# A change to a kernel

A Trainium2 kernel in raw Bass. Each change is traced through the code before it is run; then its result is given, and at the end why.

## The inputs

The reference program's inputs, by name, type and shape:

~~~text
L0_attn_hidden_states: float32 [2, 1024, 512]
L0_attn_qkv_w: float32 [12288, 512]
L0_attn_out_w: float32 [512, 4096]
L0_attn_gate_w: float32 [4096, 512]
L0_attn_norm_w: float32 [4096]
L0_ffn_gate_t: int32 [1792, 512]
L0_ffn_up_t: int32 [1792, 512]
L0_ffn_down_t: int32 [512, 1792]
L0_ffn_gate_s: float32 [1792]
L0_ffn_up_s: float32 [1792]
L0_ffn_down_s: float32 [512]
~~~

## The kernel

This version passes the check below. Parts that the changes do not touch are left out, as marked.

~~~python
from contextlib import ExitStack
import concourse.bass as bass
from concourse import mybir
from concourse.alu_op_type import AluOpType as ALU
P = 128
BATCH, SEQ, HID = 2, 1024, 512
TOK = BATCH * SEQ
HEADS, HD = 32, 128
FF = 1792
LN_EPS = 1e-5
RMS_EPS = 1e-5
SEG = 512
NSEG = TOK // SEG
HALVES = SEQ // SEG
# ... lines 15 to 19 left out
PAIRS = HEADS // 2
# ... lines 21 to 24 left out
B_11, T_2, T_3, B_21, T_1, B_22, T_4 = range(7)
# ... lines 26 to 28 left out
FACTORS = {1: (A_11, B_11), 2: (A_12, B_21), 3: (S_4, B_22), 4: (A_22, T_4),
           5: (S_1, T_1), 6: (S_2, T_2), 7: (S_3, T_3)}
# ... lines 31 to 33 left out
FG = FF // (2 * P)
# ... lines 35 to 37 left out
WIDTH_CHECKS = 3 * FF * HID // (P * HID)
CHECKS_PER_WINDOW = 3
CHECK_WINDOWS = WIDTH_CHECKS // CHECKS_PER_WINDOW
QUAD = 32
QUADS = P // QUAD
# ... lines 43 to 58 left out
def products_until(w, kind, i):
    order = FIRST_ORDER if isinstance(w, int) and w == 0 else ORDER
# ... lines 61 to 73 left out
def wait(eng, sem, value):
    if isinstance(value, int) and value <= 0:
        return
    eng.wait_ge(sem, value)
def sandwich_kernel(nc, x, w_attn, w_out, norm_w, tables, w_ints, ffn_scales, down_s, out):
    ctx = ExitStack()
    with ctx:
        def sem(name):
            return ctx.enter_context(nc.semaphore(name))
        def sb(name, shape, dt=F32, scope=ctx):
            return scope.enter_context(nc.sbuf_tensor(name, shape, dt))
# ... lines 85 to 95 left out
        tile_var = sb("tile_var", [P, 1])
        tile_stdev = sb("tile_stdev", [P, 1])
        tile_rstd = sb("tile_rstd", [P, 1])
        tile_shift = sb("tile_shift", [P, 1])
        rms_term = sb("rms_term", [P, TILES])
        block_max = sb("block_max", [P, CHECKS_PER_WINDOW])
        ints_max = sb("ints_max", [P, CHECKS_PER_WINDOW])
        part_max = sb("part_max", [P, 1])
        all_max = sb("all_max", [P, 1])
        wide = sb("wide", [P, 1], I32)
        nw = sb("nw", [P, 2])
        b_prev = sb("b_prev", [P, 2])
        fs_stage = sb("fs_stage", [P, 4])
        fs = sb("fs", [P, 4])
        def bank(name):
            return ctx.enter_context(nc.psum_tensor(name, [P, SEG], F32))
        proj = [bank(f"proj{b}") for b in range(4)]
        sc = [bank("sc0"), bank("sc1")]
        yp = [bank("yp0"), bank("yp1")]
        x_first_in = [sem(f"x_first_in{t}") for t in range(CH)]
        x_in = [None] + [sem(f"x_in{s}") for s in range(1, NSEG)]
        const_done, ln_own = sem("const_done"), sem("ln_own")
        var_ready, sd_ready, scale_ready = sem("var_ready"), sem("sd_ready"), sem("scale_ready")
        normed, xt_done = sem("normed"), sem("xt_done")
        plain_hi_done, plain_lo_done = sem("plain_hi_done"), sem("plain_lo_done")
        xf_done, t_done = sem("xf_done"), sem("t_done")
        block_hi_done = sem("block_hi_done")
        block_lo_dve, block_lo_pool = sem("block_lo_dve"), sem("block_lo_pool")
        stage_hi_done = sem("stage_hi_done")
        stage_lo_dve, stage_lo_pool = sem("stage_lo_dve"), sem("stage_lo_pool")
        stage_out = [sem(f"stage_out{j}") for j in range(3)]
        xb_in = [sem(f"xb_in{b}") for b in range(NB)]
        raw_in = [sem("raw_in0"), sem("raw_in1")]
        s_step = sem("s_step")
        whi_a_done, whi_s_done = sem("whi_a_done"), sem("whi_s_done")
        wlo_a_done, wlo_s_done = sem("wlo_a_done"), sem("wlo_s_done")
        ow_in, norm_in, ow_scaled = sem("ow_in"), sem("norm_in"), sem("ow_scaled")
        owhi_done, owlo_done = sem("owhi_done"), sem("owlo_done")
        table_in, b_kept = sem("table_in"), sem("b_kept")
        proj_done = sem("proj_done")
        s1_done, s2_done, s3_done = sem("s1_done"), sem("s2_done"), sem("s3_done")
        c22_done, c12_done, c21_done = sem("c22_done"), sem("c12_done"), sem("c21_done")
        silu_done, gate_done = sem("silu_done"), sem("gate_done")
# ... lines 139 to 145 stand in the diff
        ss_done, ghi_done, glo_done = sem("ss_done"), sem("ghi_done"), sem("glo_done")
        yproj_done, yacc_done = sem("yproj_done"), sem("yacc_done")
        attn_out = [sem("attn_out0"), sem("attn_out1")]
        tile_y_in, tile_x_in = sem("tile_y_in"), sem("tile_x_in")
        tile_added, tile_step = sem("tile_added"), sem("tile_step")
        tile_sd_ready, tile_normed = sem("tile_sd_ready"), sem("tile_normed")
        tile_turned, tile_hi_done, tile_lo_done = sem("tile_turned"), sem("tile_hi_done"), sem("tile_lo_done")
        tile_mid_out = sem("tile_mid_out")
        tile_hi_out, tile_lo_out = sem("tile_hi_out"), sem("tile_lo_out")
        check_in, block_done, max_done = sem("check_in"), sem("block_done"), sem("max_done")
        part_done, all_max_done, wide_ready = sem("part_done"), sem("all_max_done"), sem("wide_ready")
        ssum_done, rms_ready = sem("ssum_done"), sem("rms_ready")
        xres_in = [None, None, sem("xres_in2"), sem("xres_in3")]
        mid_in = sem("mid_in")
        x_t_in = [sem(f"x_t_in{s}") for s in range(HALVES)]
        mid_added = sem("mid_added")
        xhi_done, xlo_done = sem("xhi_done"), sem("xlo_done")
        ds_in, fraw_in, draw_in, fs_in = sem("ds_in"), sem("fraw_in"), sem("draw_in"), sem("fs_in")
        fs_ready = sem("fs_ready")
        fcv_done, dcv_done = sem("fcv_done"), sem("dcv_done")
        fhi_done, flo_done = sem("fhi_done"), sem("flo_done")
        dhi_done, dlo_done = sem("dhi_done"), sem("dlo_done")
        fproj_done, fsilu_done = sem("fproj_done"), sem("fsilu_done")
        hid_done, hhi_done, hlo_done = sem("hid_done"), sem("hhi_done"), sem("hlo_done")
        down_done, y2acc_done = sem("down_done"), sem("y2acc_done")
        final_done, y2_scaled = sem("final_done"), sem("y2_scaled")
        last_done, out_sent = sem("last_done"), sem("out_sent")
        two = ExitStack()
        xb = sb("xb", [P, NB, 2, RT, SEG], F32R, two)
        w_odd = sb("w_odd", [P, 2, NB, RT, P], F32R, two)
        raw = sb("raw", [P, 2, 4, RT, P], scope=two)
        w_even = sb("w_even", [P, 2, NB, RT, P], F32R, two)
        ws = sb("ws", [P, 4, RT, P], scope=two)
        k = sb("k", [P, 2, SEQ], scope=two)
        vf = sb("vf", [P, HALVES, QUADS, 2, CH, QUAD], scope=two)
        k_tok = sb("k_tok", [P, QUADS, 2, CH, QUAD], scope=two)
        tile_b = sb("tile_b", [P, HID], scope=two)
        v_tok = sb("v_tok", [P, QUADS, 2, CH, QUAD], scope=two)
        tile_a = sb("tile_a", [P, HID], scope=two)
        q = sb("q", [P, 2, SEQ], scope=two)
        pd = sb("pd", [P, HALVES, 2, CH, P], scope=two)
        kd = sb("kd", [P, HALVES, 2, CH, HD], scope=two)
        v = sb("v", [P, HALVES, CH, 2, HD], scope=two)
# ... lines 189 to 202 left out
        kt = pd[:, 0].rearrange("p h c n -> p (h c n)").rearrange("p (b h c d) -> p b h c d",
                                                                b=QUADS, h=2, c=CH)
        ow = v_tok[:, :, :, :, :].rearrange("p i h c d -> p (i h c d)").rearrange("p (h n) -> p h n", h=2)
# ... lines 206 to 238 left out
        ffn_ps = proj
        k_blocks = nc.dram_tensor("k_blocks", (HALVES, QUADS, QUAD, QUADS, 2 * CH * QUAD), F32).ap()
        v_blocks = nc.dram_tensor("v_blocks", (HALVES, QUADS, QUAD, QUADS, 2 * CH * QUAD), F32).ap()
        x_blocks = nc.dram_tensor("x_blocks", (NB, P, 2, RT, SEG), F32).ap()
        attn_first = nc.dram_tensor("attn_first", (BT, P, HID), F32).ap()
        mid_first = nc.dram_tensor("mid_first", (BT, P, HID), F32).ap()
        x_t_first = nc.dram_tensor("x_t_first", (BT, P, 2, HT, P), F32).ap()
        w_ffn = w_ints[0:GU_INTS].rearrange("(g p t u r f) -> g p t u r f", p=P, t=2, u=2, r=HT, f=P)
        w_down = w_ints[GU_INTS:].rearrange("(g p f n) -> g p f n", p=P, f=2, n=HID)
        w_blocks = w_ints.rearrange("(c p n) -> c p n", p=P, n=HID)
        x_tiles = x.rearrange("(s t p) h -> s p t h", t=CH, p=P)
        x_rows = x.rearrange("(t p) h -> t p h", p=P)
        out_tiles = out.rearrange("(s t p) h -> s p t h", t=CH, p=P)
        block = ctx.enter_context(nc.Block())
        def chunk(c):
            return slice(c * P, (c + 1) * P)
        def quad(b):
            return slice(b * QUAD, (b + 1) * QUAD)
        def half(s):
            return slice(s * SEG, (s + 1) * SEG)
        def tiles_of(s):
            return slice((s % 2) * CH, (s % 2 + 1) * CH)
        def chain(kind, j):
            return proj[(3 * kind + j) % 4]
        def blocks_view(kind, ap):
            return ap.rearrange("p (c b t) -> p c b t", c=CH, b=QUADS) if kind == VV else ap
        def projected(kind, out_block):
            h, s = OUT_AT[out_block]
            if kind == VV:
                return vf[:, s, :, h].rearrange("p b c t -> p c b t")
            return (k, q, None, g)[kind][:, h, half(s)]
        t_order = (T_1, T_2, T_3, T_4)
        norm_a = [NSEG + s for s in range(NSEG)]
        norm_b = [None, None, 2 * NSEG, 2 * NSEG + 1]
        norm_c = [2 * NSEG + 2 + s for s in range(NSEG)]
        def normed_count(number, t):
            return CH * number + t + 1
        def stages_out(eng):
            for j in range(3):
                eng.wait_ge(stage_out[j], 16 * ((2 * NB - j + 2) // 3))
        @block.sync
        def _(sp):
            def weights(w, kind, pair):
# ... lines 282 to 288 stand in the diff
                wait(sp, b_kept, n)
                wait(sp, qd_done, 4 * n)
                wait(sp, kd_done, 4 * n)
                sp.dma_start(table[:, :], tables[pair]).then_inc(table_in, 16)
            def k_write(n, s):
                sp.wait_ge(turned, 4 * n + 4 - 2 * s)
                sp.dma_start(k_blocks[s].rearrange("i t b n -> (i t) (b n)"),
                             kt.rearrange("p b h c d -> p (b h c d)")).then_inc(k_out, 16)
# ... lines 297 to 302 stand in the diff
            def v_write(n, s):
                sp.wait_ge(silu_done, silus_until(n, VV, OUT21 if s == 0 else OUT12))
                sp.dma_start(v_blocks[s].rearrange("i d b n -> (i d) (b n)"),
                             vf[:, s].rearrange("p b h c t -> p (b h c t)")).then_inc(v_out[s], 16)
            def v_read(n, s):
# ... lines 308 to 318 stand in the diff
            def stage_write(j):
                i, b = j // NB, j % NB
                if j % 2 == 0:
                    sp.wait_ge(stage_lo_dve, j // 2 + 1)
                else:
                    sp.wait_ge(stage_lo_pool, j // 2 + 1)
                sp.dma_start(x_blocks[b, :, :, i], stage[:, j % 3].bitcast(F32)).then_inc(stage_out[j % 3], 16)
            def ffn_activations(s, part, i):
                sp.wait_ge(proj_done, products_until(STEPS - 1, GG, i))
                sp.dma_start(x_t0[:, s, part].bitcast(F32).rearrange("p t h n -> p t (h n)"),
                             x_t_first[s * CH:(s + 1) * CH, :, part].rearrange("t p h n -> p t (h n)"))\
                    .then_inc(x_t_in[s], 16)
            def window(w, pair, next_weights=True, second_batch=False):
                a = w - 1
                weights(w, GG, pair)
                out_weights(a, pair - 1 if not isinstance(pair, int) else (pair - 1) % PAIRS)
                if next_weights:
                    weights(w + 1, KK, pair + 1 if not isinstance(pair, int) else (pair + 1) % PAIRS)
                k_write(w, 1)
                k_read(w, 1)
                k_write(w, 0)
                k_read(w, 0)
                if next_weights:
                    weights(w + 1, QQ, pair + 1 if not isinstance(pair, int) else (pair + 1) % PAIRS)
                v_write(w, 1)
                v_write(w, 0)
                if second_batch:
                    activations(B_11, 1)
                v_read(w, 0)
# ... lines 348 to 353 stand in the diff
                    sp.wait_ge(tile_hi_out, 16 * BT)
                    sp.wait_ge(tile_lo_out, 16 * BT)
                    ffn_activations(0, 0, 1)
                    ffn_activations(0, 1, 6)
                v_read(w, 1)
# ... lines 359 to 367 stand in the diff
                    activations(B_22, 3)
                    activations(T_4, 4)
            def first_window():
                for s in (2, 3):
                    sp.wait_ge(xt_done, BT)
                    sp.dma_start(y[:, tiles_of(s)], x_tiles[s]).then_inc(x_in[s], 16)
                weights(0, VV, 0)
                weights(0, GG, 0)
                weights(1, KK, 1)
                k_write(0, 1)
                k_read(0, 1)
                k_write(0, 0)
                for j in range(3):
                    stage_write(j)
                k_read(0, 0)
                weights(1, QQ, 1)
                stage_write(3)
                stage_write(4)
                v_write(0, 1)
                v_write(0, 0)
                stage_write(5)
                v_read(0, 0)
                weights(1, VV, 1)
                stage_write(6)
                v_read(0, 1)
                pair_table(1, 1)
                for j in range(NB, 2 * NB):
                    stage_write(j)
            for t in range(CH):
                sp.dma_start(y[:, t], x_tiles[0, :, t]).then_inc(x_first_in[t], 16)
            weights(0, KK, 0)
            sp.dma_start(y[:, tiles_of(1)], x_tiles[1]).then_inc(x_in[1], 16)
            weights(0, QQ, 0)
            pair_table(0, 0)
            first_window()
            window(1, 1)
            with sp.Fori(2, PAIRS - 1) as w:
                window(w, w)
            window(PAIRS - 1, PAIRS - 1, second_batch=True)
            window(PAIRS, 0)
            with sp.Fori(PAIRS + 1, STEPS - 1) as w:
                window(w, w - PAIRS)
            window(STEPS - 1, PAIRS - 1, next_weights=False)
# ... lines 411 to 425 left out
            sp.wait_ge(kd_done, 4 * STEPS)
# ... lines 427 to 453 left out
        def _(pool):
# ... lines 455 to 495 left out
            def add_squares(a, s, h, first=False):
                pool.wait_ge(sq_done, att_until(a, s, h))
                total = sumsq[:, half(s)]
                if first and h == 0:
# ... lines 500 to 511 left out
            def window(w, first=False, next_weights=True, rms_of=None, tile=None):
                a = w - 1
                combine_weights(w, VV)
                split_out_lo(a)
                split_lo_s(w, VV)
                split_lo_a(w, VV)
                gated_lo(a, 0, 0)
                gated_lo(a, 0, 1)
                if rms_of is not None:
                    pool.wait_ge(ssum_done, rms_of + 1)
                add_squares(a, 0, 0, first)
                add_squares(a, 0, 1)
                combine_weights(w, GG)
                query_decay(w, 0, 0)
                split_lo_s(w, GG)
                split_lo_a(w, GG)
                add_squares(a, 1, 0, first)
                if next_weights:
                    combine_weights(w + 1, KK)
                gated_lo(a, 1, 0)
                gated_lo(a, 1, 1)
                query_decay(w, 0, 1)
                add_squares(a, 1, 1)
                query_decay(w, 1, 0)
                query_decay(w, 1, 1)
                if tile is not None:
                    add_tile(tile)
                if next_weights:
                    split_lo_s(w + 1, KK)
                    split_lo_a(w + 1, KK)
                    combine_weights(w + 1, QQ)
                    split_lo_s(w + 1, QQ)
                    split_lo_a(w + 1, QQ)
            def block_lo(b, count):
                pool.wait_ge(block_hi_done, count)
                src = xf[:, 1, RT:HT] if b == B_22 else tt[:, (T_2, T_3, T_1, T_4).index(b)]
                pool.tensor_tensor(xb[:, b, 1], src, xb[:, b, 0].bitcast(F32),
                                   ALU.subtract).then_inc(block_lo_pool, 1)
            def stage_lo(j):
                b = j % NB
                if b in (B_11, B_21, B_22):
                    src = xf1[:, int(b == B_22), int(b != B_11)]
                else:
                    src = tt1[:, (T_2, T_3, T_1, T_4).index(b)]
# ... lines 556 to 558 left out
            def first_window():
                block_lo(T_1, 3)
# ... lines 561 to 628 left out
            window(1, first=True)
# ... lines 630 to 636 left out
            window(PAIRS + 1, first=True, rms_of=0, tile=0)
# ... lines 638 to 690 left out
        def _(act):
# ... lines 692 to 704 left out
            def plain_hi(t):
                act.wait_ge(xt_done, t + 1)
                act.activation(xb[:, B_11:B_21 + 1:B_21 - B_11, 0, :, chunk(t)],
# ... lines 708 to 716 left out
            def block_hi(b):
# ... lines 718 to 720 left out
                else:
                    act.wait_ge(t_done, t_order.index(b) + 1)
                    src = tt[:, (T_2, T_3, T_1, T_4).index(b)]
# ... lines 724 to 734 left out
            def stage_hi(j):
                i, b = j // NB, j % NB
                if b in (B_11, B_21, B_22):
                    act.wait_ge(xf_done, BT + 4 * (i + 1))
                    src = xf1[:, int(b == B_22), int(b != B_11)]
                else:
                    act.wait_ge(t_done, 4 * (i + 1) + t_order.index(b) + 1)
                    src = tt1[:, (T_2, T_3, T_1, T_4).index(b)]
                wait(act, stage_out[j % 3], 16 * (j // 3))
                act.activation(stage[:, j % 3, 0], src, ACT.Copy).then_inc(stage_hi_done, 1)
            def mate_product(w, kind, i):
                if kind >= VV:
                    act.wait_ge(proj_done, products_until(w, kind - 2, i))
                elif not (isinstance(w, int) and w == 0):
# ... lines 749 to 759 left out
            def split_out_hi(a):
                if isinstance(a, int) and a == 0:
# ... lines 762 to 793 left out
            def k_decay(n, s, h):
                if h == 0:
                    act.wait_ge(k_in, 16 * QUADS * (2 * n + 2 - s))
                    act.wait_ge(table_in, 16 * (n + 1))
                wait(act, contrib_done, att_until(n - 1, s, h))
                act.activation(kd[:, s, h].rearrange("p c (i d) -> p i c d", i=QUADS), k_tok[:, :, h],
                               ACT.Copy,
                               scale=table[:, TAB_K + h:TAB_K + h + 1]).then_inc(kd_done, 1)
# ... lines 802 to 816 left out
            def load_tile(i):
                if isinstance(i, int) and i == 0:
                    act.wait_ge(max_done, WIDTH_CHECKS + 1)
# ... lines 820 to 854 left out
            def window(w, next_weights=True, checks=None, first_done=False, finish=None, begin=None,
                       into_ffn=False):
                a = w - 1
                if checks is not None:
                    look_at_ints(checks)
# ... lines 860 to 863 left out
                if finish is not None:
                    tile_root(finish)
# ... lines 866 to 868 left out
                if finish is not None:
                    normalise_tile(finish)
# ... lines 871 to 877 left out
                if finish is not None:
                    tile_hi(finish)
                square(a, 0, 1)
                gated_hi(a, 0, 1)
                if checks is not None:
                    look_at_ints(checks + 1)
# ... lines 884 to 890 left out
                if finish is not None:
                    store_tile(finish)
# ... lines 893 to 905 left out
                if checks is not None:
                    look_at_ints(checks + 2)
                if begin is not None:
                    load_tile(begin)
# ... lines 910 to 923 left out
                if begin is not None:
                    keep_mid(begin)
# ... lines 926 to 936 left out
            def first_window():
# ... lines 938 to 940 left out
                block_hi(T_1)
# ... lines 942 to 1013 left out
            with act.Fori(2, PAIRS - 1) as w:
                window(w, checks=3 * w - 6)
            window(PAIRS - 1, checks=WIDTH_CHECKS - CHECKS_PER_WINDOW)
            window(PAIRS)
            window(PAIRS + 1, first_done=True, begin=0)
            with act.Fori(PAIRS + 2, PAIRS + BT + 1) as w:
                window(w, finish=w - (PAIRS + 2), begin=w - (PAIRS + 1))
            window(PAIRS + BT + 1, finish=BT - 1)
# ... lines 1022 to 1139 left out
        def _(dve):
# ... lines 1141 to 1172 left out
            def plain_lo(t):
                dve.wait_ge(plain_hi_done, t + 1)
                plain = xb[:, B_11:B_21 + 1:B_21 - B_11]
# ... lines 1176 to 1179 left out
            def combine(done, b, b11, b21, b12, b22, t2, t3, t1, t4):
                if b == T_1:
# ... lines 1182 to 1190 left out
            def combine_first(b):
                if b == T_1:
# ... lines 1193 to 1202 left out
            def block_lo(b, count):
                dve.wait_ge(block_hi_done, count)
                dve.tensor_tensor(xb[:, b, 1], tt[:, (T_2, T_3, T_1, T_4).index(b)],
                                  xb[:, b, 0].bitcast(F32), ALU.subtract).then_inc(block_lo_dve, 1)
            def stage_lo(j):
                b = j % NB
                if b in (B_11, B_21, B_22):
                    src = xf1[:, int(b == B_22), int(b != B_11)]
                else:
                    src = tt1[:, (T_2, T_3, T_1, T_4).index(b)]
                dve.wait_ge(stage_hi_done, j + 1)
                dve.tensor_tensor(stage[:, j % 3, 1], src, stage[:, j % 3, 0].bitcast(F32),
                                  ALU.subtract).then_inc(stage_lo_dve, 1)
            def scale_out_weights(a):
                dve.wait_ge(ow_in, 16 * (a + 1))
                dve.wait_ge(norm_in, 16 * (a + 1))
                for h in range(2):
                    dve.tensor_scalar(ow[:, h], ow[:, h], nw[:, h:h + 1], None,
                                      ALU.mult).then_inc(ow_scaled, 1)
            def keep_s2(w, kind):
                dve.wait_ge(proj_done, products_until(w, kind, 6))
                dve.wait_ge(s1_done, kinds_until(w, kind))
                dve.tensor_tensor(projected(kind, OUT21), blocks_view(kind, chain(kind, 1)[:, :]),
                                  projected(kind, OUT12), ALU.add).then_inc(s2_done, 1)
            def keep_s3(w, kind):
                dve.wait_ge(proj_done, products_until(w, kind, 5))
                dve.tensor_tensor(projected(kind, OUT22), blocks_view(kind, chain(kind, 1)[:, :]),
                                  projected(kind, OUT12), ALU.add).then_inc(s3_done, 1)
            def finish_22(w, kind):
                dve.wait_ge(proj_done, products_until(w, kind, 7))
                dve.wait_ge(s3_done, kinds_until(w, kind))
                c22 = projected(kind, OUT22)
                dve.tensor_tensor(c22, blocks_view(kind, chain(kind, 2)[:, :]), c22,
                                  ALU.add).then_inc(c22_done, 1)
            def finish_12(w, kind):
                dve.wait_ge(proj_done, products_until(w, kind, 3))
                c12 = projected(kind, OUT12)
                dve.tensor_tensor(c12, blocks_view(kind, chain(kind, 1)[:, :]), c12,
                                  ALU.add).then_inc(c12_done, 1)
            def finish_21(w, kind):
                dve.wait_ge(proj_done, products_until(w, kind, 4))
                dve.wait_ge(s2_done, kinds_until(w, kind))
                c21 = projected(kind, OUT21)
                dve.tensor_tensor(c21, blocks_view(kind, chain(kind, 2)[:, :]), c21,
                                  ALU.add).then_inc(c21_done, 1)
            def turn_k(n, s, h):
                if h == 0:
                    dve.wait_ge(silu_done, silus_until(n, KK, OUT12 if s == 1 else OUT21))
                    if s == 1:
                        wait(dve, attn_done, att_until(n - 1, 0, 1))
                    else:
                        dve.wait_ge(k_out, 16 * (2 * n + 1))
                dve.transpose(kt[:, :, h], k[:, h, half(s)].rearrange("p (c b t) -> p b c t", c=CH, b=QUADS))\
# ... lines 1256 to 1265 stand in the diff
                    dve.wait_ge(k_out, 32 * (n + 1))
                    dve.wait_ge(table_in, 16 * (n + 1))
                wait(dve, attn_done, att_until(n - 1, s, h))
                mask = table[:, TAB_D + h * P:TAB_D + (h + 1) * P]
                dve.tensor_tensor(pd[:, s, h], sc[h][:, :].rearrange("p (c n) -> p c n", c=CH),
                                  mask.unsqueeze(1).to_broadcast([P, CH, P]),
                                  ALU.mult).then_inc(pdec_done, 1)
            def keep_b(n):
                dve.tensor_copy(b_prev[:, :], table[:, TAB_B:TAB_B + 2]).then_inc(b_kept, 1)
            def update_state(a, s, h):
                dve.wait_ge(contrib_done, att_until(a, s, h))
                if s == 0 and h == 0:
                    if isinstance(a, int) and a == 0:
                        stages_out(dve)
                    dve.wait_ge(b_kept, a + 1)
                done = states_until(a, s, h) - (CH - s)
                for c in range(CH - s):
                    new = sc[h][:, chunk(c)]
                    if c == 0 and s == 0:
                        dve.tensor_copy(state[:, h, 0], new).then_inc(state_done, 1)
                        continue
                    wait(dve, state_done, done + c if c > 0 else states_until(a, 0, h))
                    dve.scalar_tensor_tensor(state[:, h, c], state[:, h, (c - 1) % CH],
                                             b_prev[:, h:h + 1], new,
                                             ALU.mult, ALU.add).then_inc(state_done, 1)
            def gate(a, s, h):
                dve.wait_ge(sq_done, att_until(a, s, h))
                dve.wait_ge(gate_done, gates_until(a, OUT21))
                at = g[:, h, half(s)]
                dve.tensor_tensor(at, sc[h][:, :], at, ALU.mult).then_inc(gated_done, 1)
            def add_out(a, t, first=False):
                dve.wait_ge(yproj_done, BT * a + t + 1)
                if first:
                    dve.tensor_copy(y[:, t], yp[t % 2][:, :]).then_inc(yacc_done, 1)
                else:
                    dve.tensor_tensor(y[:, t], yp[t % 2][:, :], y[:, t], ALU.add).then_inc(yacc_done, 1)
            def look_at_block(c, j):
                dve.wait_ge(check_in, 16 * (c + 1))
                dve.wait_ge(max_done, c + 1)
                dve.tensor_reduce(block_max[:, j:j + 1], check[:, :], AX.X, ALU.max,
                                  apply_absolute_value=True).then_inc(block_done, 1)
                dve.wait_ge(block_done, c + 1)
                dve.tensor_tensor(ints_max[:, j:j + 1], ints_max[:, j:j + 1], block_max[:, j:j + 1],
                                  ALU.max).then_inc(max_done, 1)
            def rms(b, psum):
                dve.wait_ge(ssum_done, b + 1)
                dve.tensor_scalar(rms_term[:, b * BT:(b + 1) * BT], psum[:, 0:BT],
                                  LN_EPS / (HEADS * HD), LN_EPS * RMS_EPS,
                                  ALU.mult, ALU.add).then_inc(rms_ready, 1)
            def first_statistics(tiles):
                for t in tiles:
                    dve.wait_ge(yacc_done, BT * (PAIRS - 1) + t + 1)
                    tile_statistics(y_tile(t // CH), norm_a[t // CH], t % CH)
            def first_variances():
                dve.wait_ge(rms_ready, 1)
                for s in range(HALVES):
                    norm_variances(norm_a[s], extra=rms_term[:, s * CH:(s + 1) * CH])
            def statistics_of(i, n):
                dve.wait_ge(tile_added, i + 1)
                dve.bn_stats(tile_stats[:, :], tile_a[:, :]).then_inc(tile_step, 1)
                dve.wait_ge(tile_step, 5 * i + 1)
                keep_b(n)
                dve.bn_aggr(tile_meanvar[:, :], tile_stats[:, :]).then_inc(tile_step, 1)
                dve.wait_ge(tile_step, 5 * i + 2)
                dve.tensor_scalar(tile_var[:, :], tile_meanvar[:, 1:2], LN_EPS, None,
                                  ALU.add).then_inc(tile_step, 1)
            def scales_of(i):
                dve.wait_ge(tile_sd_ready, i + 1)
                dve.reciprocal(tile_rstd[:, :], tile_stdev[:, :]).then_inc(tile_step, 1)
                dve.wait_ge(tile_step, 5 * i + 4)
                dve.scalar_tensor_tensor(tile_shift[:, :], tile_meanvar[:, 0:1], -1.0, tile_rstd[:, :],
                                         ALU.mult, ALU.mult).then_inc(tile_step, 1)
            def tile_lo(i):
                dve.wait_ge(tile_hi_done, i + 1)
# ... lines 1340 to 1346 stand in the diff
                    first_statistics((6, 7))
                    first_variances()
                keep_s2(w, KK)
                update_state(a, 0, 0)
                update_state(a, 0, 1)
                if rms_of is not None:
                    norm_scales(norm_a[0])
                    norm_scales(norm_a[1])
                if finish is not None:
                    scales_of(finish)
                keep_s3(w, KK)
                scale_out_weights(a)
                finish_22(w, KK)
                finish_12(w, KK)
                gate(a, 0, 0)
# ... lines 1362 to 1367 stand in the diff
                turn_k(w, 1, 1)
                if checks is not None:
                    look_at_block(checks, 0)
                update_state(a, 1, 0)
                keep_s3(w, QQ)
                turn_k(w, 0, 0)
                finish_22(w, QQ)
                turn_k(w, 0, 1)
                update_state(a, 1, 1)
                finish_12(w, QQ)
                if first and rms_of is not None:
                    dve.wait_ge(attn_out[0], 16)
                add_out(a, 0, first)
                finish_21(w, QQ)
                gate(a, 1, 0)
                add_out(a, 1, first)
                keep_s2(w, VV)
                add_out(a, 2, first)
                if checks is not None:
                    look_at_block(checks + 1, 1)
                gate(a, 1, 1)
                add_out(a, 3, first)
                keep_s3(w, VV)
                finish_22(w, VV)
                finish_12(w, VV)
                finish_21(w, VV)
                keep_s2(w, GG)
                decay_scores(w, 0, 0)
                decay_scores(w, 0, 1)
                if checks is not None:
                    look_at_block(checks + 2, 2)
                if ends_first:
                    first_statistics(range(CH))
                if first and rms_of is not None:
                    dve.wait_ge(attn_out[1], 16)
                add_out(a, 4, first)
                decay_scores(w, 1, 0)
                keep_s3(w, GG)
                finish_22(w, GG)
                add_out(a, 5, first)
                decay_scores(w, 1, 1)
                if begin is not None:
                    statistics_of(begin, w)
                else:
                    keep_b(w)
                turn_v(w, 0, 0)
                finish_12(w, GG)
                turn_v(w, 0, 1)
                if ends_first:
                    first_statistics((4, 5))
# ... lines 1418 to 1425 stand in the diff
                norm_statistics(y_tile(2), 2)
                norm_scales(2)
                keep_s3(0, KK)
                finish_22(0, KK)
                finish_12(0, KK)
                dve.wait_ge(x_in[3], 16)
                norm_statistics(y_tile(3), 3)
                finish_21(0, KK)
                norm_scales(3)
                keep_s2(0, QQ)
                turn_k(0, 1, 0)
                turn_k(0, 1, 1)
                keep_s3(0, QQ)
                finish_22(0, QQ)
                turn_k(0, 0, 0)
                turn_k(0, 0, 1)
                combine_second(0)
                finish_12(0, QQ)
                finish_21(0, QQ)
                stage_lo(0)
                stage_lo(2)
                keep_s2(0, VV)
                keep_s3(0, VV)
                finish_22(0, VV)
                stage_lo(4)
                finish_12(0, VV)
                finish_21(0, VV)
                stage_lo(6)
                keep_s2(0, GG)
                decay_scores(0, 0, 0)
                decay_scores(0, 0, 1)
                turn_v(0, 0, 0)
                turn_v(0, 0, 1)
                combine_second(1)
                decay_scores(0, 1, 0)
                keep_s3(0, GG)
                finish_22(0, GG)
                decay_scores(0, 1, 1)
                keep_b(0)
                stage_lo(8)
                finish_12(0, GG)
                finish_21(0, GG)
                turn_v(0, 1, 0)
                turn_v(0, 1, 1)
                stage_lo(10)
                stage_lo(12)
            dve.memset(ints_max[:, :], 0.0).then_inc(max_done, 1)
            for t in range(CH):
                dve.wait_ge(x_first_in[t], 16)
                tile_statistics(y_tile(0), 0, t)
            norm_variances(0)
            norm_scales(0)
            dve.wait_ge(x_in[1], 16)
            norm_statistics(y_tile(1), 1)
            for t in range(CH):
                plain_lo(t)
            norm_scales(1)
            combine_first(T_1)
            combine_first(T_2)
            block_lo(T_2, 1)
            combine_first(T_3)
            combine_first(T_4)
            block_lo(T_3, 2)
            block_lo(T_4, 5)
            first_window()
# ... lines 1491 to 1497 stand in the diff
            window(PAIRS + 1, first=True, rms_of=0, begin=0)
            with dve.Fori(PAIRS + 2, PAIRS + BT + 1) as w:
                window(w, finish=w - (PAIRS + 2), begin=w - (PAIRS + 1))
            window(PAIRS + BT + 1, finish=BT - 1)
            with dve.Fori(PAIRS + BT + 2, STEPS - 2) as w:
                window(w)
            dve.wait_ge(all_max_done, 1)
            dve.tensor_scalar(wide[:, :], all_max[:, :], F32R_EXACT, None,
                              ALU.is_gt).then_inc(wide_ready, 1)
            window(STEPS - 2)
            window(STEPS - 1)
            def variances_a(s):
                dve.wait_ge(rms_ready, s // 2 + 1)
                norm_variances(norm_a[s], extra=rms_term[:, s * CH:(s + 1) * CH])
            def statistics_b(s):
                for t in range(CH):
                    dve.wait_ge(mid_added, CH * (s - 2) + t + 1)
                    tile_statistics(y_tile(s), norm_b[s], t)
                norm_variances(norm_b[s])
            def mid_lo(s, tiles):
                for t in tiles:
                    tile = (s - 2) * CH + t
                    dve.wait_ge(xhi_done, tile + 1)
                    dve.tensor_tensor(x_t1[:, s - 2, 1, t].rearrange("p h n -> p (h n)"), sc[t % 2][:, :],
                                      x_t1[:, s - 2, 0, t].rearrange("p h n -> p (h n)").bitcast(F32),
                                      ALU.subtract).then_inc(xlo_done, 1)
            def add_out_and_statistics(a, tiles):
                for t in tiles:
                    add_out(a, t)
                    dve.wait_ge(yacc_done, BT * a + t + 1)
                    tile_statistics(y_tile(2 + t // CH), norm_a[2 + t // CH], t % CH)
            def new_scales(n):
                wait(dve, hid_done, 4 * n)
                dve.wait_ge(fs_in, 16 * (n + 1))
                dve.tensor_copy(fs[:, :], fs_stage[:, :]).then_inc(fs_ready, 1)
                dve.wait_ge(fs_ready, n + 1)
            def hidden(m, t):
                dve.wait_ge(fproj_done, 4 * m + 2 * t + 2)
                dve.wait_ge(fsilu_done, 2 * m + t + 1)
                dve.scalar_tensor_tensor(hid[:, t], ffn_ps[2 * t + 1][:, :], fs[:, 2 + t:3 + t],
                                         hid[:, t], ALU.mult, ALU.mult).then_inc(hid_done, 1)
            def y2_tile(seg, t):
                return y2[seg // 2][:, (seg % 2) * CH + t]
            def add_down(d, seg, t, first=False):
                dve.wait_ge(down_done, 4 * d + t + 1)
                tile = y2_tile(seg, t)
                if first:
# ... lines 1545 to 1559 left out
            def ffn_step(m, d, seg, scales=None, first=False, turn=None):
                if scales is not None:
                    new_scales(scales)
                for t in range(2):
# ... lines 1564 to 1566 left out
                    add_down(d, seg, 2 * t, first)
                    add_down(d, seg, 2 * t + 1, first)
            def numbered_step(m, turn=None):
                d = m - 1
                ffn_step(m, d, 2 * (d // (2 * FG)) + d % 2, scales=m // 2 if m % 2 == 0 else None,
                         first=d % (2 * FG) < 2, turn=turn)
# ... lines 1573 to 1589 left out
            for t in range(CH):
                add_down(0, 0, t, first=True)
# ... lines 1592 to 1598 left out
            for t in range(CH):
                add_down(1, 1, t, first=True)
# ... lines 1601 to 1665 left out
        def _(pe):
# ... lines 1667 to 1679 left out
            def product(w, kind, i, x_wait=False):
# ... lines 1681 to 1684 left out
                if i == 6:
                    pe.wait_ge(wlo_s_done, n)
                    if kind == KK:
                        wait(pe, gate_done, gates_until(w - 1, OUT11) if not (isinstance(w, int) and w == 0) else 0)
# ... lines 1689 to 1718 left out
            def contributions(a, s, h):
                if s == 0:
                    pe.wait_ge(kd_done, 4 * a + 4)
# ... lines 1722 to 1724 left out
                pe.wait_ge(v_done, att_until(a, s, 1))
# ... lines 1726 to 1836 left out
            def window(w, x_wait=False, rms_of=None, tile=None):
                a = w - 1
                if rms_of is not None:
                    sums_of_squares(rms_of, yp[0])
# ... lines 1841 to 1862 left out
                if rms_of is not None:
                    pe.wait_ge(rms_ready, rms_of + 1)
# ... lines 1865 to 1907 left out
            window(PAIRS + 1, rms_of=0)
# ... lines 1909 to 2045 left out
~~~

## The check

Each version is built for the chip and then run in the instruction-level simulator with its race detector on. The run must end, and the outputs must be finite and agree with the reference within bounds. A version can fail by a data race, a semaphore race, a deadlock, NaN or inf, wrong values, a read of memory that it has not written, or a refusal by the build. The simulator fills memory that was never written with NaN and refuses most reads of bytes that still belong to an earlier tile.

## Change 1, to the kernel above

~~~diff
--- before.py
+++ after.py
@@ -139,7 +139,7 @@
         turned = sem("turned")
         k_out, k_in = sem("k_out"), sem("k_in")
         v_out = [sem("v_out0"), sem("v_out1")]
-        v_in, v_done = sem("v_in"), sem("v_done")
+        v_in, v_done = [sem("v_in0"), sem("v_in1")], sem("v_done")
         score_done, contrib_done, attn_done = sem("score_done"), sem("contrib_done"), sem("attn_done")
         kd_done, qd_done, pdec_done = sem("kd_done"), sem("qd_done"), sem("pdec_done")
         state_done, gated_done, sq_done = sem("state_done"), sem("gated_done"), sem("sq_done")
@@ -282,7 +282,7 @@
                 wait(sp, wlo_a_done, kinds_until(w, kind) - 2)
                 sp.dma_start(raw[:, kind % 2], w_attn[pair, kind]).then_inc(raw_in[kind % 2], 16)
             def out_weights(a, pair):
-                sp.wait_ge(v_done, 4 * a + 4)
+                sp.wait_ge(v_done, 4 * a + (2 if isinstance(a, int) and a == PAIRS - 1 else 4))
                 sp.dma_start(ow, w_out[pair]).then_inc(ow_in, 16)
                 sp.dma_start(nw[:, :], norm_w[pair]).then_inc(norm_in, 16)
             def pair_table(n, pair):
@@ -297,6 +297,8 @@
             def k_read(n, s):
                 sp.wait_ge(k_out, 16 * (2 * n + 2 - s))
                 wait(sp, kd_done, 4 * n + 2 - 2 * s)
+                if isinstance(n, int) and n == PAIRS and s == 1:
+                    sp.wait_ge(v_done, 4 * n)
                 for b in range(QUADS):
                     sp.dma_start(k_tok[quad(b)].rearrange("t i h c d -> t i (h c d)"),
                                  k_blocks[s, :, :, b].rearrange("i t n -> t i n")).then_inc(k_in, 16)
@@ -308,11 +310,14 @@
                 sp.wait_ge(v_out[s], 16 * (n + 1))
                 if s == 0:
                     wait(sp, owlo_done, n)
+                elif isinstance(n, int) and n == PAIRS - 1:
+                    sp.wait_ge(kd_done, 4 * n + 4)
                 else:
                     sp.wait_ge(v_done, 4 * n + 2)
+                landing = k_tok if isinstance(n, int) and n == PAIRS - 1 and s == 1 else v_tok
                 for b in range(QUADS):
-                    sp.dma_start(v_tok[quad(b)].rearrange("d i h c t -> d i (h c t)"),
-                                 v_blocks[s, :, :, b].rearrange("i d n -> d i n")).then_inc(v_in, 16)
+                    sp.dma_start(landing[quad(b)].rearrange("d i h c t -> d i (h c t)"),
+                                 v_blocks[s, :, :, b].rearrange("i d n -> d i n")).then_inc(v_in[s], 16)
             def activations(b, i):
                 sp.wait_ge(proj_done, products_until(PAIRS - 1, GG, i))
                 sp.dma_start(xb[:, b].bitcast(F32), x_blocks[b]).then_inc(xb_in[b], 16)
@@ -348,6 +353,8 @@
                 if second_batch:
                     activations(T_2, 6)
                     activations(T_3, 7)
+                    activations(B_21, 2)
+                    activations(T_1, 5)
                 if next_weights:
                     weights(w + 1, VV, pair + 1 if not isinstance(pair, int) else (pair + 1) % PAIRS)
                 else:
@@ -359,9 +366,6 @@
                 if not next_weights:
                     ffn_activations(1, 0, 7)
                     ffn_activations(1, 1, 2)
-                if second_batch:
-                    activations(B_21, 2)
-                    activations(T_1, 5)
                 if next_weights:
                     pair_table(w + 1, pair + 1 if not isinstance(pair, int) else (pair + 1) % PAIRS)
                 if second_batch:
@@ -1256,10 +1260,11 @@
                     .then_inc(turned, 1)
             def turn_v(n, s, h):
                 if h == 0:
-                    dve.wait_ge(v_in, 16 * QUADS * (2 * n + 1 + s))
+                    dve.wait_ge(v_in[s], 16 * QUADS * (n + 1))
                 wait(dve, attn_done, att_until(n - 1, s, 1))
+                landing = k_tok if isinstance(n, int) and n == PAIRS - 1 and s == 1 else v_tok
                 dve.transpose(v[:, s, :, h].rearrange("p c (i d) -> p c i d", i=QUADS),
-                              v_tok[:, :, h].rearrange("p i c t -> p c i t")).then_inc(v_done, 1)
+                              landing[:, :, h].rearrange("p i c t -> p c i t")).then_inc(v_done, 1)
             def decay_scores(n, s, h):
                 dve.wait_ge(score_done, att_until(n, s, h))
                 if s == 0 and h == 0:
@@ -1340,7 +1345,8 @@
                 dve.wait_ge(tile_mid_out, 16 * (i + 1))
                 dve.tensor_tensor(tile_a[:, :].bitcast(F32R), yp[0][:, :], tile_b[:, :],
                                   ALU.subtract).then_inc(tile_lo_done, 1)
-            def window(w, first=False, checks=None, rms_of=None, ends_first=False, finish=None, begin=None):
+            def window(w, first=False, checks=None, rms_of=None, ends_first=False, finish=None, begin=None,
+                       late_turn=False):
                 a = w - 1
                 if rms_of is not None:
                     rms(rms_of, yp[0])
@@ -1362,6 +1368,9 @@
                 finish_21(w, KK)
                 keep_s2(w, QQ)
                 gate(a, 0, 1)
+                if ends_first:
+                    turn_v(a, 1, 0)
+                    turn_v(a, 1, 1)
                 if finish is not None:
                     tile_lo(finish)
                 turn_k(w, 1, 0)
@@ -1418,8 +1427,9 @@
                 add_out(a, 6, first)
                 finish_21(w, GG)
                 add_out(a, 7, first)
-                turn_v(w, 1, 0)
-                turn_v(w, 1, 1)
+                if not late_turn:
+                    turn_v(w, 1, 0)
+                    turn_v(w, 1, 1)
             def first_window():
                 keep_s2(0, KK)
                 dve.wait_ge(x_in[2], 16)
@@ -1491,7 +1501,7 @@
             window(1, first=True)
             with dve.Fori(2, PAIRS - 1) as w:
                 window(w, checks=3 * w - 6)
-            window(PAIRS - 1, checks=WIDTH_CHECKS - CHECKS_PER_WINDOW)
+            window(PAIRS - 1, checks=WIDTH_CHECKS - CHECKS_PER_WINDOW, late_turn=True)
             dve.wait_ge(max_done, WIDTH_CHECKS + 1)
             dve.tensor_reduce(part_max[:, :], ints_max[:, :], AX.X, ALU.max).then_inc(part_done, 1)
             window(PAIRS, ends_first=True)
~~~

### Trace

1. Hunks in order.
- `v_in` becomes two semaphores, `v_in0` and `v_in1`.
- `out_weights` waits `v_done` at 4a+2 instead of 4a+4 for a = 15. It writes `ow` (a view of `v_tok`) and `nw`.
- `k_read` gains `wait_ge(v_done, 4 * n)` for n = 16, s = 1. It writes `k_tok`.
- `v_read(15, 1)` lands in `k_tok` after `kd_done` 64. All V reads increment `v_in[s]`.
- `activations(B_21, 2)` and `activations(T_1, 5)` move ahead of `weights(16, VV)` and `v_read(15, 1)`.
- `turn_v` waits `v_in[s]` at 64(n+1) and reads `k_tok` for (15, 1).
- DVE window 15 (`late_turn`) skips `turn_v(15, 1, *)`; window 16 (`ends_first`) runs it after `gate(a, 0, 1)`.

2. Do the compile-time tests fire consistently? PAIRS is 32 // 2 = 16. On SP, `window(PAIRS - 1, PAIRS - 1, second_batch=True)` and `window(PAIRS, 0)` use plain ints, so `v_read` sees n = 15, `out_weights` sees a = 15 and `k_read` sees n = 16. On DVE, `late_turn=True` goes only to window 15 and `ends_first=True` only to window 16, where a = 15 is an int. The loops `Fori(2, PAIRS - 1)` stop at 14. All places agree on one event.

3. Counts on `v_in`. Each `v_read(n, s)` issues QUADS = 4 DMAs of 16, so 64 on `v_in[s]`. First trip n = 0: 64 on each; n = 15: 1024; n = 16: 1088. `turn_v` waits 64(n+1), which needs every increment issued so far on that semaphore. Could the next group of four DMAs fill a wait early? `v_read(16, 1)` is issued after `v_done` 66 and so after `turn_v(15, 1)`. `v_read(16, 0)` waits `v_out[0]` at 272, whose write waits for window 16's V silu, and DVE's finishing of that V block follows `turn_v(15, 0)`. No wait is ambiguous. The total stays near 131 semaphores, against the 256 on the core, of which some are reserved.

4. Counts on `v_done`. Windows 0 to 14 give 60. `turn_v(15, 0, 0)` and `(15, 0, 1)` give 62 in window 15. `turn_v(15, 1, *)` gives 64 in window 16, before `turn_v(16, 0, *)`, which gives 66. PE's `pe.wait_ge(v_done, att_until(a, s, 1))` therefore still maps to the intended tiles, since program order on DVE was kept as (15,0), (15,1), (16,0), (16,1).

5. Is `ow` overwritten while `v_tok` is still in use? At `v_done` 62 both transposes that read `v_tok` for (15, 0) have completed. They waited `v_in[0]` 1024, so those DMAs had landed. The other half lands in `k_tok`, so nothing else writes `v_tok`. The next writer, `v_read(16, 0)`, keeps `wait(sp, owlo_done, n)`. For `nw`, the last reader `scale_out_weights(14)` lies before `v_read(15, 0)`, which waited `owlo_done` 15. That closes it.

6. `k_tok` under the V data. Earlier readers are the four `k_decay(15, ...)` activations, each `.then_inc(kd_done, 1)`; `sp.wait_ge(kd_done, 4 * n + 4)` = 64 requires all of them. Earlier writers, the `k_read(15, *)` DMAs, were awaited through `k_in` by that same ACT code. The following writer is `k_read(16, 1)`, held by `v_done` 64, so the transposes have finished reading. `k_in` itself is not incremented by the V DMAs, so ACT's `k_in` waits keep their meaning. `k_tok` and `v_tok` are both `[P, QUADS, 2, CH, QUAD]` F32, so the slices and rearranges hold and the transpose operand is legal as before.

7. Does `v_read(15, 1)` waiting `kd_done` 64 hang SP? In the old order the next wait of that kind was `pair_table(16)`, with `wait(sp, kd_done, 4 * n)` = 64, in the same window. K decays of window 15 need `k_in`, `table_in` and `contrib_done` of 14, all fed by SP instructions issued earlier. No cycle appears.

8. The moved activations wait on GG products 2 and 5 of window 15. Do those products need anything now queued behind them? `weights(16, VV)` feeds Pool's `combine_weights(w, VV)` at the start of window 16. `pair_table(16)` serves window 16. `v_read(15, 1)` feeds only the late transpose. On DVE, `keep_s3(w, GG)` precedes `turn_v(w, 0, 0)`, whose `v_read(15, 0)` was already issued. The products do not depend on later SP work. The overwrite of `xb[:, b]` is still guarded by `products_until(PAIRS - 1, GG, i)`.

9. Does DVE's new place for `turn_v(15, 1, *)` close a cycle with PE? Before it DVE needs `update_state(15, 0, *)`, hence `contributions(15, 0, *)`, with `v_done` 62 and `kd_done` 64: both met. It also needs `scale_out_weights(15)`, hence `ow_in`, which is why `out_weights` had to be loosened: with 64 there DVE would wait on itself. At 62 it is free. Then come `keep_s2(16, QQ)`, needing QQ product 6, and `gate(15, 0, 1)`, needing the s = 0 attention. PE must do those before `contributions(15, 1, 0)`, which waits 64. The PE window body is left out, so its order is not visible. In DVE's own order `update_state(a, 1, 0)` follows `keep_s2(w, QQ)`, both gates and `turn_k(w, 1, 1)`. `contributions(a, 1, 0)` shares `sc[0]` with the attention that `gate(a, 0, 0)` reads, so it must follow that gate. That order fits but does not prove the PE side.

10. SP in window 16: `k_write(16, 1)` waits `turned` 66, and `turn_k(16, 1, *)` comes after the late transposes on DVE. The added `v_done` 64 wait is thus met about then and cannot block ahead of its producer. The late transposes need only `v_read(15, 1)`, issued in window 15, and `attn_done` of 14.

11. Do `v_blocks[1]` and `vf[:, 1]` stay safe? `v_write(16, 1)` waits for the silu of V block OUT12 in window 16. DVE's `finish_12(16, VV)`, which completes that block, comes after `turn_v(15, 1)` waited `v_in[1]` 1024, so the read-back from `v_blocks[1]` is done. `vf[:, 1]` was read by a DMA whose `v_out[1]` preceded that read-back. Also `v[:, 1]`: the transpose waits `att_until(14, 1, 1)`, unchanged, and PE reads it only after `v_done` 64.

12. Weighing: every moved access has a matching wait. The riskiest new access is V data in `k_tok`, closed by `kd_done` 64 before it and `v_done` 64 in `k_read(16, 1)` after it. The remaining danger is a deadlock if PE issues `contributions(15, 1, 0)` ahead of QQ product 6 in window 16, which no printed line shows. The forecast is a pass.

Verdict before the run: it passes the check (chance of passing: 80 in 100).

### Result

The version passed the check. It also gave the right result on a Trainium2 chip.

## Why change 1 passed

A near version failed with a semaphore race:

~~~text
SemaphoreRace: DVE (I-5020) waits for semaphore $162 v_in >= 1984, which can be met by SP (I-338) (incremented it to 1936), SP (I-339) (incremented it to 1952), SP (I-340) (incremented it to 1968), SP (I-341) (incremented it to 1984) and also by SP (I-354) (incremented it to 2000), SP (I-355) (incremented it to 2016), SP (I-356) (incremented it to 2032), SP (I-357) (incremented it to 2048): on hardware the wait may pass after either.
~~~

From that version to this one:

~~~diff
--- before.py
+++ after.py
@@ -140,5 +140,5 @@
         k_out, k_in = sem("k_out"), sem("k_in")
         v_out = [sem("v_out0"), sem("v_out1")]
-        v_in, v_done = sem("v_in"), sem("v_done")
+        v_in, v_done = [sem("v_in0"), sem("v_in1")], sem("v_done")
         score_done, contrib_done, attn_done = sem("score_done"), sem("contrib_done"), sem("attn_done")
         kd_done, qd_done, pdec_done = sem("kd_done"), sem("qd_done"), sem("pdec_done")
@@ -318,5 +318,5 @@
                 for b in range(QUADS):
                     sp.dma_start(landing[quad(b)].rearrange("d i h c t -> d i (h c t)"),
-                                 v_blocks[s, :, :, b].rearrange("i d n -> d i n")).then_inc(v_in, 16)
+                                 v_blocks[s, :, :, b].rearrange("i d n -> d i n")).then_inc(v_in[s], 16)
             def activations(b, i):
                 sp.wait_ge(proj_done, products_until(PAIRS - 1, GG, i))
@@ -1261,5 +1261,5 @@
             def turn_v(n, s, h):
                 if h == 0:
-                    dve.wait_ge(v_in, 16 * QUADS * (2 * n + 1 + s))
+                    dve.wait_ge(v_in[s], 16 * QUADS * (n + 1))
                 wait(dve, attn_done, att_until(n - 1, s, 1))
                 landing = k_tok if isinstance(n, int) and n == PAIRS - 1 and s == 1 else v_tok
~~~

The easiest break was `turn_v`'s wait on V reads. The passing kernel let `v_read(15, 1)` start only after `sp.wait_ge(v_done, 4 * n + 2)`, that is 62, so `turn_v(15, 0)` had already passed its wait. This change sends that half to `k_tok` behind `sp.wait_ge(kd_done, 4 * n + 4)`, so both halves' DMAs can be in flight together.

The near version kept one `v_in`. Its wait for n = 15, s = 0 is 16·4·(2·15+1) = 1984. The first four DMAs (I-338 to I-341) reach 1984, and the next four (I-354 to I-357, by the count `v_read(15, 1)`) go on to 2048. The later group's increments could fill the count before the first group had landed. The Trainium skill's DMA page gives the same rule: one semaphore per in-flight slot.

`.then_inc(v_in[s], 16)` with `dve.wait_ge(v_in[s], 16 * QUADS * (n + 1))` prevents it: each half waits for 1024 on its own semaphore. Successive groups on one semaphore stay ordered. `v_read(16, 0)` follows `out_weights(15, ...)` on SP, which waited `v_done` 62; `v_read(16, 1)` itself waits `v_done` 66.

The trace in hindsight. The forecast was right. Step 3 decided it: it counted 64 per group on each of `v_in0` and `v_in1`, asked whether a later group could fill an earlier wait, and found none. It did not say why one shared semaphore would fail. Steps 5 and 6 close the reuse of `v_tok` and `k_tok`. Recounted and confirmed: 131 semaphores, 1024, 272, `turned` 66, `kd_done` 64. Step 9 rested on left-out PE lines, as it said; step 8's statement that the GG products need no later SP work also rests on PE order that is not printed. The pass settles both doubts for the simulator, and the correct chip run shows no hang there.

To carry over. When a change lets two groups of DMAs that count on one semaphore be in flight together while a wait counts only the first, find which old wait kept the second group behind the first group's increments or behind the wait that counts them, and check that each group now has its own semaphore with recounted values.
